# A change to a kernel

A Trainium2 kernel in raw Bass. Each change is traced through the code before it is run; then its result is given, and at the end why.

## The inputs

From the reference program:

~~~python
kernel_name = 'mk_gnn_resnorm_d4_gnn_r64_590b6a'
~~~

The reference program's inputs, by name, type and shape:

~~~text
x: float32 [50000, 256]
src: int32 [25000]
dst: int32 [25000]
edge_type_16: int32 [25000]
edge_type_24: int32 [25000]
edge_weight: float32 [25000]
L0_gnn_W: float32 [256, 512]
L0_gnn_gamma: float32 [256]
L0_gnn_beta: float32 [256]
L1_gnn_W1: float32 [16, 64, 4, 4]
L1_gnn_root1: float32 [256, 256]
L1_gnn_bias1: float32 [256]
L1_gnn_W2: float32 [16, 64, 4, 4]
L1_gnn_root2: float32 [256, 256]
L1_gnn_bias2: float32 [256]
L2_gnn_relation_emb: float32 [24, 256]
L2_gnn_fc_w: float32 [256, 512]
L2_gnn_fc_b: float32 [256]
L3_gnn_W1: float32 [256, 256]
L3_gnn_b1: float32 [256]
L3_gnn_W2: float32 [256, 256]
L3_gnn_b2: float32 [256]
~~~

## The kernel

This version passes the check below. Parts that the changes do not touch are left out, as marked.

~~~python
from contextlib import ExitStack
import numpy as np
import concourse.bass as bass
from concourse import mybir
F32 = mybir.dt.float32
BF16 = mybir.dt.bfloat16
F16 = mybir.dt.float16
I32 = mybir.dt.int32
ALU = mybir.AluOpType
ACT = mybir.ActivationFunctionType
AX = mybir.AxisListType
P = 128
N_NODES, D, N_EDGES = 50000, 256, 25000
TILES = -(-N_NODES // P)
ROWS = TILES * P
RING = 8
# ... lines 17 to 21 left out
ITEMS = ITEM_CHUNKS * P
R1, R2 = 16, 24
GROUP = 32
K3 = 3 * GROUP
# ... lines 26 to 28 left out
OTHER, NODE, KIND, WEIGHT = range(4)
LOAD, STORE, LAST = range(3)
class Graph:
    def __init__(self, sb, name):
        self.meta = sb(f"{name}_meta", [P, ITEMS, 4], F32)
        self.keep = sb(f"{name}_keep", [P, ITEMS], F32)
        self.share = sb(f"{name}_share", [P, ITEMS], F32)
        self.table = sb(f"{name}_table", [1, 3, ITEMS], I32)
        self.groups = sb(f"{name}_groups", [1, 1], I32)
# ... lines 38 to 40 left out
def at(group, offset):
    return group * RING + offset, offset % RING, group + offset // RING
class Phase:
# ... lines 44 to 54 left out
    def sb(self, name, shape, dt):
        return self.ctx.enter_context(self.nc.sbuf_tensor(f"{self.name}_{name}", shape, dt))
    def ps(self, name, shape, dt=F32):
        return self.ctx.enter_context(self.nc.psum_tensor(f"{self.name}_ps_{name}", shape, dt))
# ... lines 59 to 66 left out
def load_groups(eng, graph):
    return eng.value_load(graph.groups[0:1, 0:1], min_val=1, max_val=-(-MAX_ITEMS // RING))
def move_tiles(sp, graph, s, tiles, source, result, target, residual=None, lead=0):
# ... lines 70 to 76 left out
        sp.dma_start(tiles[:, slot, :], source[bass.ds(row, P), :]).then_inc(s["in_x"][slot], 16)
# ... lines 78 to 84 left out
    rows = rows_of(load_regs, LOAD, 0)
    for k in range(RING):
        load(rows[k], k)
    groups = load_groups(sp, graph)
    rows = rows_of(load_regs, LOAD, RING)
    for k in range(lead):
        load(rows[k], k, k + 1)
    with sp.Fori(0, groups) as g:
        rows, next_rows = rows_of(store_regs, STORE, g * RING), rows_of(load_regs, LOAD, (g + 1) * RING + lead)
        for k in range(RING):
            item = g * RING + k
            if lead:
                load(next_rows[k], (k + lead) % RING, item + (lead + 1))
            sp.wait_ge(s["out_ready"], item + 1)
            sp.dma_start(target[bass.ds(rows[k], P), :], result[:, k, :]).then_inc(s["stored"][k], 16)
            if not lead:
                load(next_rows[k], k, item + 1)
    for slot in range(RING):
        sp.wait_ge(s["stored"][slot], (groups + 1) * 16)
        sp.sem_inc(s["passed"], 1)
# ... lines 105 to 111 stand in the diff
        pool.memset(gathered[:, slot, :], 0.0).then_inc(s["g_zeroed"], 1)
    pool.wait_ge(s["g_zeroed"], RING)
    if gathered.shape[2] > D:
        for slot in range(RING):
            pool.memset(gathered[:, slot, D:], 1.0).then_inc(s["g_zeroed"], 1)
        pool.wait_ge(s["g_zeroed"], 2 * RING)
    def gather(item, slot):
        pool.tensor_copy(index[:, slot, :], graph.meta[:, bass.ds(item, 1), OTHER].bitcast(I32))\
            .then_inc(s["index_copied"], 1)
        pool.wait_ge(s["index_copied"], item + 1)
        pool.sem_inc(s["passed"], 1)
        pool.indirect_dma_start(gathered[:, slot, 0:D], None, source[0:N_NODES, :],
                                bass.IndirectOffsetOnAxis(ap=index[:, slot, :], axis=0),
                                bounds_check=limit, oob_is_err=False).then_inc(s["in_g"][slot], 16)
# ... lines 126 to 134 stand in the diff
    for slot in range(extra):
        pool.wait_ge(s[s["g_last"]], groups * RING + slot + 1)
        pool.sem_inc(s["passed"], 1)
        gather((groups + 1) * RING + slot, slot)
    for slot in range(RING):
        pool.wait_ge(s["in_g"][slot], (groups + 1 + (slot < extra)) * 16)
        pool.sem_inc(s["passed"], 1)
def ring_sems(ph, x_done, g_done="g_done", residual=False):
    s = {k: ph.sem(k) for k in ("zeroed", "out_ready", "passed", "g_zeroed", "index_copied")}
    s["in_x"] = [ph.sem(f"in_x{k}") for k in range(RING)]
    s["in_g"] = [ph.pool_dma_sem(f"in_g{k}") for k in range(RING)]
    s["stored"] = [ph.sem(f"stored{k}") for k in range(RING)]
    if residual:
        s["in_res"] = [ph.sem(f"in_res{k}") for k in range(RING)]
        s["res_done"] = ph.sem("res_done")
    s["name"], s["x_done"], s["g_last"] = ph.name, x_done, g_done
# ... lines 151 to 154 left out
    def step(self, instruction):
        self.count += 1
        instruction.then_inc(self.sem, 1)
        self.eng.wait_ge(self.sem, self.count)
# ... lines 159 to 162 left out
        self.iota_kind = sb("iota_kind", [P, K3], F32)
# ... lines 164 to 171 left out
        self.ident = sb("ident", [P, P], F32)
        self.ident_b = sb("ident_b", [P, P], BF16)
        self.before = sb("before", [P, P], BF16)
        self.not_before = sb("not_before", [P, P], BF16)
def make_constants(nc, c):
    with Phase(nc, "const") as ph:
        made, numbered, spared = ph.sem("made"), ph.sem("numbered"), ph.sem("spared")
# ... lines 179 to 228 left out
        s_hot, s_hist, s_start = ph.sem("hot"), ph.sem("hist"), ph.sem("start")
# ... lines 230 to 264 left out
                def make(column, k, sem):
                    for o in range(2):
                        a = dve.snap(column + o * (EC + 1)) if not isinstance(column, int) else column + o * (EC + 1)
                        dve.tensor_scalar(onehot[0:EP, o, k, :], c.iota16[0:EP, :], flat(bucket)[:, bass.ds(a, 1)], None,
                                          ALU.is_equal).then_inc(sem, 1)
# ... lines 270 to 436 left out
def pass_wait(eng, s, sem, value):
    eng.wait_ge(sem, value)
    eng.sem_inc(s["passed"], 1)
def one_hot(dve, c, graph, out, item, weight, sem):
    dve.tensor_scalar(out, c.iota[:, 0:P], graph.meta[:, bass.ds(item, 1), NODE],
                      weight, ALU.is_equal, ALU.mult).then_inc(sem, 1)
class Pair:
    def __init__(self, group, n):
        self.number = group * PAIRS + n
        self.item = group * RING + 2 * n
        self.slot = 2 * n % RING
        self.lap = group + n // PAIRS
        self.both = slice(self.slot, self.slot + 2)
    def each(self):
        return [(self.item + q, self.slot + q) for q in range(2)]
    def wait(self, eng, sem):
        eng.wait_ge(sem, self.number + 1)
    def wait_items(self, eng, sem):
        eng.wait_ge(sem, self.item + 2)
def run_pairs(eng, graph, steps):
    groups = load_groups(eng, graph)
    for n in range(-max(ahead for _, ahead in steps), 0):
        for step, ahead in steps:
# ... lines 460 to 467 left out
        self.sum, self.minus_mean, self.squares, self.sd, self.scale, self.bias = (
            ph.sb(f"{name}_{k}", [P, RING], F32) for k in ("sum", "minus_mean", "squares", "sd", "scale", "bias"))
        self.junk = ph.sb(f"{name}_junk", [P, 2, D], F32)
        self.centred, self.squared, self.rooted, self.scaled, self.shifted = (
            ph.sem(f"{name}_{k}") for k in ("centred", "squared", "rooted", "scaled", "shifted"))
        self.eps = eps
    def centre(self, dve, pair):
        dve.tensor_scalar(self.minus_mean[:, pair.both], self.sum[:, pair.both], -1.0 / D, None, ALU.mult)\
            .then_inc(self.centred, 1)
# ... lines 477 to 484 left out
    def invert(self, dve, pair):
        pair.wait(dve, self.rooted)
        dve.reciprocal(self.scale[:, pair.both], self.sd[:, pair.both]).then_inc(self.scaled, 1)
    def shift(self, dve, pair):
        pair.wait(dve, self.scaled)
        dve.tensor_tensor(self.bias[:, pair.both], self.minus_mean[:, pair.both], self.scale[:, pair.both], ALU.mult)\
            .then_inc(self.shifted, 1)
    def apply(self, act, s, pair, result, values):
        pass_wait(act, s, self.shifted, pair.number + 1)
        for _, k in pair.each():
            act.wait_ge(s["stored"][k], (pair.lap + 1) * 16)
            act.activation(result[:, k, :], values[:, k, :], ACT.Identity, scale=self.scale[:, k:k + 1],
                           bias=self.bias[:, k:k + 1]).then_inc(s["out_ready"], 1)
def mean_layer(nc, c, graph, w, gamma, beta, eps, x_in, x_out):
    with Phase(nc, "l0") as ph:
        x, gathered, agg_t, x_t, products, scaled, shifted, summed, result = (
            ph.sb(k, [P, RING, D], F32) for k in ("x", "gathered", "agg_t", "x_t", "products", "scaled", "shifted",
                                                  "summed", "result"))
        index = ph.sb("index", [P, RING, 1], I32)
        hot = ph.sb("hot", [P, RING, P], F32)
        ps_a = [ph.ps(f"a{k}", [P, 2 * D])[:, 0:D] for k in range(2)]
        ps_x = [ph.ps(f"x{k}", [P, 2 * D])[:, 0:D] for k in range(2)]
        ps_b = [ph.ps(f"b{k}", [P, 2 * D])[:, 0:D] for k in range(4)]
        s = ring_sems(ph, "summed", "a_done")
# ... lines 509 to 520 left out
                def make(pair):
                    for j, k in pair.each():
                        one_hot(dve, c, graph, hot[:, k, :], j, graph.meta[:, bass.ds(j, 1), WEIGHT], s["made"])
# ... lines 524 to 554 left out
                dve.sem_inc(s["acc"], 1)
# ... lines 556 to 561 left out
                def evacuate(pair):
                    for j, k in pair.each():
                        act.wait_ge(s["turned"], j + 1)
                        act.copy(x_t[:, k, :], ps_x[k % 2]).then_inc(s["xt"], 1)
# ... lines 566 to 583 left out
                def turn(pair):
                    for j, k in pair.each():
                        pe.wait_ge(s["in_x"][k], (pair.lap + 1) * 16)
                        for f in range(2):
                            last = pe.transpose(ps_x[k % 2][:, f * P:(f + 1) * P], x[:, k, f * P:(f + 1) * P], c.ident[:])
                        last.then_inc(s["turned"], 1)
# ... lines 590 to 605 left out
        self.st, self.ag, self.dev, self.inv = (ph.sem(f"{name}_{k}") for k in ("st", "ag", "dev", "inv"))
    def moments(self, dve, s, values, j, p):
        dve.bn_stats(self.stats[:, p, :], values).then_inc(self.st, 1)
        pass_wait(dve, s, self.st, j + 1)
        dve.bn_aggr(self.mv[:, p, :], self.stats[:, p, :]).then_inc(self.ag, 1)
    def deviation(self, act, eps, j, p):
        act.wait_ge(self.ag, j + 1)
        act.activation(self.sd[:, p:p + 1], self.mv[:, p, 1:2], ACT.Sqrt, bias=eps[:]).then_inc(self.dev, 1)
    def inverse(self, dve, j, p):
        dve.wait_ge(self.dev, j + 1)
        dve.reciprocal(self.rs[:, p:p + 1], self.sd[:, p:p + 1]).then_inc(self.inv, 1)
    def apply(self, dve, out, values, p):
        return dve.tensor_scalar(out, values, self.mv[:, p, 0:1], self.rs[:, p:p + 1], ALU.subtract, ALU.mult)
def count_edges(nc, c, graph, node_rows):
    HALF = RING // 2
    with Phase(nc, "count") as ph:
        hot = ph.sb("hot", [P, RING, P], BF16)
        kind = ph.sb("kind", [P, RING, R1], BF16)
        window = ph.sb("window", [P, R1, ITEMS], F32)
        total = ph.sb("total", [P, R1, ITEMS], F32)
# ... lines 626 to 633 left out
        s = {k: ph.sem(k) for k in ("made", "counted", "taken", "zeroed", "passed", "turned", "named", "named_out",
                                    "summed", "hot_t", "kind2", "looked", "own", "shared", "chain", "last")}
        row_in = [ph.sem(f"row{h}") for h in range(2)]
        with nc.Block() as block:
# ... lines 638 to 654 left out
                    sp.sem_inc(s["passed"], 1)
# ... lines 656 to 660 left out
                def make(item, half):
                    for q in range(HALF):
                        dve.tensor_scalar(hot[:, half * HALF + q, :], c.iota16[:, 0:P],
                                          graph.meta[:, bass.ds(item + q, 1), NODE], None, ALU.is_equal)
                    kinds(kind[:, half * HALF:(half + 1) * HALF, :], item, HALF).then_inc(s["made"], 1)
# ... lines 666 to 675 left out
                dve.sem_inc(s["passed"], 1)
# ... lines 677 to 682 left out
                    dve.sem_inc(s["passed"], 1)
# ... lines 684 to 718 left out
            def _(pe):
# ... lines 720 to 724 left out
                with pe.Fori(0, groups) as g:
                    for half in range(2):
                        pe.wait_ge(s["made"], g * 2 + half + 1)
                        pe.wait_ge(s["taken"], g * 2 + half + 1)
                        for q in range(HALF):
                            k = half * HALF + q
                            last = pe.matmul(ps_c[half][:, q * R1:(q + 1) * R1], hot[:, k, :], kind[:, k, :],
                                             start=True, stop=True)
                        last.then_inc(s["counted"], 1)
                regs = [pe.alloc_register(f"last{k}") for k in range(RING)]
                pe.wait_ge(s["summed"], 1)
                with pe.Fori(0, (groups + 1) // 2) as pair:
                    for h in range(2):
                        g = pair * 2 + h
                        pe.load(regs, graph.table[0:1, LAST, bass.ds(g * RING, RING)])
                        pass_wait(pe, s, s["hot_t"], g + 1)
                        for k in range(RING):
                            item = pe.snap(regs[k], min_val=0, max_val=ITEMS - 1)
                            last = pe.matmul(ps_e[h][:, k * R1:(k + 1) * R1], hot_t[:, h, k, :],
                                             total[:, :, bass.ds(item, 1)].rearrange("p r k -> p (r k)"), start=True, stop=True)
# ... lines 745 to 1043 stand in the diff
LN_SCALE = 16
class InverseRoot:
    def __init__(self, ph, name):
        self.v = ph.sb(f"{name}_v", [P, 2], F32)
        self.log = ph.sb(f"{name}_log", [P, 2], F32)
        self.y = ph.sb(f"{name}_y", [P, 2], F32)
        self.a = ph.sb(f"{name}_a", [P, 2], F32)
        self.b = ph.sb(f"{name}_b", [P, 2], F32)
        self.root = ph.sb(f"{name}_root", [P, 2], F32)
        self.have_v, self.logged, self.first, self.s_a, self.s_b, self.done = (
            ph.sem(f"{name}_{k}") for k in ("have_v", "logged", "first", "s_a", "s_b", "done"))
    def guess(self, act, shift, j, p):
        act.wait_ge(self.have_v, j + 1)
        act.activation(self.log[:, p:p + 1], self.v[:, p:p + 1], ACT.Ln, scale=float(2 ** LN_SCALE)).then_inc(self.logged, 1)
        act.wait_ge(self.logged, j + 1)
        act.activation(self.y[:, p:p + 1], self.log[:, p:p + 1], ACT.Exp, scale=-0.5, bias=shift[:])\
            .then_inc(self.first, 1)
    def refine(self, dve, j, p):
        y, q = self.y[:, p:p + 1], slice(p, p + 1)
        dve.wait_ge(self.first, j + 1)
# ... lines 1064 to 1068 left out
def attention_hop(nc, c, graph, name, head_w, tail_w, shift, x_in, x_out, residual=None):
    last_hop = residual is not None
    with Phase(nc, name) as ph:
        x = ph.sb("x", [P, RING, D], F32)
        res = ph.sb("res", [P, RING, D], F32) if last_hop else None
        gathered = ph.sb("gathered", [P, RING, D + 1], F32)
        index = ph.sb("index", [P, RING, 1], I32)
        kind = ph.sb("kind", [P, RING, GROUP], F32)
        mask = ph.sb("mask", [P, RING, P], BF16)
        kind_t = ph.sb("kind_t", [GROUP, 2, P], F32)
        x_t = ph.sb("x_t", [P, 2, D], F32)
# ... lines 1080 to 1088 left out
        sums = ph.sb("sums", [P, 4], F32)
# ... lines 1090 to 1094 left out
        squares = ph.sb("squares", [P, D], F32)
        total_sq = ph.sb("total_sq", [P, 2], F32)
        summed = ph.sb("summed", [P, 2, D], F32) if last_hop else None
        result = ph.sb("result", [P, RING, D], F32)
        restart = ph.sb("restart", [P, ITEMS], F32)
        ps_x = ph.ps("x", [P, 2 * D])
        ps_k = ph.ps("k", [P, 2 * D])
        ps_h = ph.ps("h", [P, 2 * D])
        ps_w = ph.ps("w", [P, 2 * D])
# ... lines 1104 to 1111 left out
        inv = InverseRoot(ph, "inv")
        if last_hop:
            s["summed"] = ph.sem("summed")
# ... lines 1115 to 1124 left out
                def make(j, k, lap):
                    dve.tensor_scalar(kind[:, k, :], c.iota[:, 0:GROUP], graph.meta[:, bass.ds(j, 1), KIND], None,
                                      ALU.is_equal)
                    dve.tensor_scalar(mask[:, k, :], c.iota[:, 0:P], graph.meta[:, bass.ds(j, 1), NODE], MASK,
                                      ALU.not_equal, ALU.mult).then_inc(s["made"], 1)
# ... lines 1130 to 1236 left out
                def evacuate(j, k, lap):
                    act.wait_ge(s["turned"], j + 1)
                    act.copy(x_t[:, k % 2, :], ps_x[:, 0:D]).then_inc(s["xt"], 1)
                    act.copy(kind_t[:, k % 2, :], ps_k[0:GROUP, 0:P]).then_inc(s["kt"], 1)
# ... lines 1241 to 1246 left out
                def measure(j, k, lap):
                    act.wait_ge(s["y"], j + 1)
                    act.activation(squares[:], y[:, k % 2, :], ACT.Square, accum_out=total_sq[:, k % 2:k % 2 + 1])\
                        .then_inc(s["squared"], 1)
                    inv.guess(act, shift, j, k % 2)
# ... lines 1252 to 1293 left out
                def transpose(j, k, lap):
                    pe.wait_ge(s["expo"], j + 1)
                    pe.transpose(ps_t[:, 0:P], expo[:, k % 4, 0:P], c.ident[:]).then_inc(s["t_done"], 1)
# ... lines 1297 to 1316 left out
        self.root = [sb(f"root{k}", [P, 2, D], F32) for k in range(2)]
        self.table = [sb(f"blocks{k}", [K3, 4 * D], BF16) for k in range(2)]
        self.bias = [sb(f"l1_bias{k}", [P, D], F32) for k in range(2)]
# ... lines 1320 to 1323 left out
        self.eps = sb("eps", [P, 1], F32)
        self.shift = sb("shift", [P, 1], F32)
# ... lines 1326 to 1401 left out
        def sb(name, shape, dt):
            return ctx.enter_context(nc.sbuf_tensor(name, shape, dt))
# ... lines 1404 to 1448 left out
~~~

## The check

Each version is built for the chip and then run in the instruction-level simulator with its race detector on. The run must end, and the outputs must be finite and agree with the reference within bounds. A version can fail by a data race, a semaphore race, a deadlock, NaN or inf, wrong values, a read of memory that it has not written, or a refusal by the build. The simulator fills memory that was never written with NaN and refuses most reads of bytes that still belong to an earlier tile.

## Change 1, to the kernel above

~~~diff
--- before.py
+++ after.py
@@ -105,7 +105,7 @@
         for sem in (s["in_x"][slot],) if residual is None else (s["in_x"][slot], s["in_res"][slot]):
             sp.wait_ge(sem, (groups + 1 + (slot < lead)) * 16)
             sp.sem_inc(s["passed"], 1)
-def gather_rows(pool, graph, s, index, gathered, source, extra=0):
+def gather_rows(pool, graph, s, index, gathered, source, extra=0, more=None):
     limit = pool.alloc_register(f"limit_{s['name']}")
     pool.reg_mov(limit, N_NODES - 1)
     for slot in range(RING):
@@ -126,9 +126,15 @@
     for k in range(RING):
         gather(k, k)
     groups = load_groups(pool, graph)
+    if more:
+        step, ahead = more
+        for n in range(ahead):
+            step(Pair(0, n))
     with pool.Fori(0, groups) as g:
         for k in range(RING):
             item, slot, _ = at(g, k)
+            if more and k % 2 == 0:
+                step(Pair(g, k // 2 + ahead))
             pool.wait_ge(s[s["g_last"]], item + 1)
             pool.sem_inc(s["passed"], 1)
             gather(item + RING, slot)
@@ -745,299 +751,264 @@
                         last.then_inc(s["looked"], 1)
 def relation_layer(nc, c, graph, name, root, table, bias, eps, x_in, x_out, residual=None):
     with Phase(nc, name) as ph:
-        x = ph.sb("x", [P, RING, D], F32)
-        res = None if residual is None else ph.sb("res", [P, RING, D], F32)
-        gathered = ph.sb("gathered", [P, RING, D], F32)
+        x, gathered, x_t, total, biased, result = (
+            ph.sb(k, [P, RING, D], F32) for k in ("x", "gathered", "x_t", "total", "biased", "result"))
+        res, summed = (None, None) if residual is None else (ph.sb(k, [P, RING, D], F32) for k in ("res", "summed"))
         index = ph.sb("index", [P, RING, 1], I32)
-        hot = ph.sb("hot", [P, 2, P], F32)
+        hot = ph.sb("hot", [P, RING, P], F32)
         kind = ph.sb("kind", [P, RING, K3], BF16)
         first = ph.sb("first", [P, RING], F32)
-        kind_t = ph.sb("kind_t", [K3, 2, P], BF16)
-        x_t = ph.sb("x_t", [P, 2, D], F32)
-        part = ph.sb("part", [P, 4, D], F32)
-        message = ph.sb("message", [P, 2, 2, D], F32)
-        total = ph.sb("total", [P, 2, D], F32)
-        biased = ph.sb("biased", [P, 4, D], F32)
-        summed = ph.sb("summed", [P, 2, D], F32)
-        result = ph.sb("result", [P, RING, D], F32)
-        ps_x = [ph.ps(f"x{k}", [P, 2 * D])[:, 0:D] for k in range(2)]
+        kind_t = ph.sb("kind_t", [K3, RING, P], BF16)
+        part = ph.sb("part", [P, 2, 4, D], F32)
+        message = ph.sb("message", [P, 4, 2, D], F32)
+        ps_x = ph.ps("x", [P, 2, D])
         ps_k = ph.ps("k", [P, 4 * D], BF16)
-        ps_w = ph.ps("w", [P, 4 * D])
-        ps_b = [ph.ps(f"b{k}", [P, 2 * D])[:, 0:D] for k in range(2)]
-        s = ring_sems(ph, "a_done", "multiplied", residual is not None)
-        for k in ("made_kind", "made_hot", "a_done", "xt", "kt", "w_done", "multiplied", "message", "b_done", "total",
-                  "biased"):
+        ps_w = [ph.ps(f"w{k}", [P, 4 * D]) for k in range(2)]
+        ps_b = [ph.ps(f"b{k}", [P, 2, D]) for k in range(2)]
+        s = ring_sems(ph, "turned", "multiplied", residual is not None)
+        for k in ("made_kind", "made_hot", "turned", "xt", "kt", "w_done", "multiplied", "message", "b_done", "total",
+                  "biased", "summed"):
             s[k] = ph.sem(k)
-        norm = OldNorm(ph, s, "norm") if residual is not None else None
+        norm = Norm(ph, "norm", eps) if residual is not None else None
         with nc.Block() as block:
             @block.sync
             def _(sp):
-                move_tiles(sp, graph, s, x, x_in, result, x_out, None if residual is None else (res, residual))
+                move_tiles(sp, graph, s, x, x_in, result, x_out, None if residual is None else (res, residual), lead=4)
             @block.gpsimd
             def _(pool):
-                gather_rows(pool, graph, s, index, gathered, x_in)
+                def add_bias(pair):
+                    for j, k in pair.each():
+                        pool.wait_ge(s["stored"][k], (pair.lap + 1) * 16)
+                        pool.sem_inc(s["passed"], 1)
+                        if residual is None:
+                            pool.wait_ge(s["total"], j + 2)
+                            pool.sem_inc(s["passed"], 1)
+                            pool.tensor_tensor(biased[:, k, :], total[:, k, :], bias[:], ALU.add).then_inc(s["biased"], 1)
+                        else:
+                            pool.wait_ge(s["in_res"][k], (pair.lap + 1) * 16)
+                            pool.sem_inc(s["passed"], 1)
+                            pool.tensor_tensor(biased[:, k, :], res[:, k, :], bias[:], ALU.add).then_inc(s["res_done"], 1)
+                gather_rows(pool, graph, s, index, gathered, x_in, more=(add_bias, 0 if residual is None else 3))
             @block.vector
             def _(dve):
-                def make_kind(j, k, lap):
-                    dve.tensor_scalar(first[:, k:k + 1], graph.keep[:, bass.ds(j, 1)], -1.0, 1.0, ALU.mult, ALU.add)
-                    dve.tensor_scalar(kind[:, k, :], c.iota_kind[:], graph.meta[:, bass.ds(j, 1), KIND], None,
-                                      ALU.is_equal).then_inc(s["made_kind"], 1)
-                def make_hot(j, k, lap):
-                    one_hot(dve, c, graph, hot[:, k % 2, :], j, graph.share[:, bass.ds(j, 1)], s["made_hot"])
-                def multiply(j, k, lap):
-                    dve.wait_ge(s["in_g"][k], (lap + 1) * 16)
-                    dve.wait_ge(s["w_done"], j + 1)
-                    rows = gathered[:, k, :].rearrange("p (b i) -> p i b", i=4).unsqueeze(3).broadcast_to([P, 4, 64, 4])
-                    dve.tensor_tensor(part[:].rearrange("p i (b o) -> p i b o", o=4), rows,
-                                      ps_w[:].rearrange("p (i b o) -> p i b o", i=4, o=4), ALU.mult)\
-                        .then_inc(s["multiplied"], 1)
-                    dve.wait_ge(s["multiplied"], j + 1)
-                    dve.tensor_tensor(message[:, k % 2, :, :], part[:, 0:2, :], part[:, 2:4, :], ALU.add)\
-                        .then_inc(s["message"], 1)
-                def finish(j, k, lap):
-                    p = k % 2
-                    dve.wait_ge(s["b_done"], j + 1)
-                    dve.scalar_tensor_tensor(total[:, p, :], total[:, 1 - p, :], graph.keep[:, bass.ds(j, 1)],
-                                             ps_b[p], ALU.mult, ALU.add).then_inc(s["total"], 1)
-                    make_hot(*at_plus(j, k, lap, 2))
-                    dve.wait_ge(s["total"], j + 1)
-                    dve.tensor_tensor(biased[:, k % 4, :], total[:, p, :], bias[:], ALU.add).then_inc(s["biased"], 1)
-                    if residual is not None:
-                        dve.wait_ge(s["in_res"][k], (lap + 1) * 16)
-                        dve.wait_ge(s["biased"], j + 1)
-                        dve.tensor_tensor(summed[:, p, :], biased[:, k % 4, :], res[:, k, :], ALU.add)\
-                            .then_inc(s["res_done"], 1)
-                        dve.wait_ge(s["res_done"], j + 1)
-                        norm.moments(dve, s, summed[:, p, :], j, p)
-                def normalise(j, k, lap):
-                    norm.inverse(dve, j, k % 2)
-                    dve.wait_ge(s["stored"][k], (lap + 1) * 16)
-                    dve.wait_ge(norm.inv, j + 1)
-                    norm.apply(dve, result[:, k, :], summed[:, k % 2, :], k % 2).then_inc(s["out_ready"], 1)
+                def make_kind(pair):
+                    dve.tensor_scalar(first[:, pair.both], graph.keep[:, bass.ds(pair.item, 2)], -1.0, 1.0, ALU.mult, ALU.add)
+                    for j, k in pair.each():
+                        dve.tensor_scalar(kind[:, k, :], c.iota_kind[:], graph.meta[:, bass.ds(j, 1), KIND], None,
+                                          ALU.is_equal).then_inc(s["made_kind"], 1)
+                def make_hot(pair):
+                    for j, k in pair.each():
+                        one_hot(dve, c, graph, hot[:, k, :], j, graph.share[:, bass.ds(j, 1)], s["made_hot"])
+                def multiply(pair):
+                    if not isinstance(pair.number, int) or pair.number > 0:
+                        pass_wait(dve, s, s["message"], pair.item)
+                    for j, k in pair.each():
+                        dve.wait_ge(s["in_g"][k], (pair.lap + 1) * 16)
+                        dve.wait_ge(s["w_done"], j + 1)
+                        rows = gathered[:, k, :].rearrange("p (b i) -> p i b", i=4).unsqueeze(3).broadcast_to([P, 4, 64, 4])
+                        dve.tensor_tensor(part[:, k % 2].rearrange("p i (b o) -> p i b o", o=4), rows,
+                                          ps_w[k % 2][:].rearrange("p (i b o) -> p i b o", i=4, o=4), ALU.mult)\
+                            .then_inc(s["multiplied"], 1)
+                def add_parts(pair):
+                    for j, k in pair.each():
+                        dve.wait_ge(s["multiplied"], j + 1)
+                        dve.tensor_tensor(message[:, k % 4], part[:, k % 2, 0:2, :], part[:, k % 2, 2:4, :], ALU.add)\
+                            .then_inc(s["message"], 1)
+                def add_up(pair):
+                    pass_wait(dve, s, s["b_done"], pair.number + 1)
+                    for j, k in pair.each():
+                        dve.wait_ge(s["total"], j + 1)
+                        dve.scalar_tensor_tensor(total[:, k, :], total[:, (k - 1) % RING, :],
+                                                 graph.keep[:, bass.ds(j, 1)], ps_b[k // 2 % 2][:, k % 2, :],
+                                                 ALU.mult, ALU.add).then_inc(s["total"], 1)
+                def add_residual(pair):
+                    pass_wait(dve, s, s["res_done"], pair.item + 2)
+                    for j, k in pair.each():
+                        dve.wait_ge(s["total"], j + 2)
+                        dve.scalar_tensor_tensor(summed[:, k, :], total[:, k, :], 1.0, biased[:, k, :], ALU.mult, ALU.add,
+                                                 accum_out=norm.sum[:, k:k + 1]).then_inc(s["summed"], 1)
+                def centre(pair):
+                    pair.wait_items(dve, s["summed"])
+                    norm.centre(dve, pair)
                 dve.memset(total[:], 0.0).then_inc(s["zeroed"], 1)
                 dve.memset(result[:], 0.0).then_inc(s["zeroed"], 1)
                 dve.wait_ge(s["zeroed"], 2)
-                groups = load_groups(dve, graph)
-                for k in range(RING):
-                    make_kind(*at(0, k))
-                make_hot(*at(0, 0))
-                make_hot(*at(0, 1))
-                multiply(*at(0, 0))
-                multiply(*at(0, 1))
-                finish(*at(0, 0))
-                with dve.Fori(0, groups) as g:
-                    for k in range(RING):
-                        multiply(*at(g, k + 2))
-                        finish(*at(g, k + 1))
-                        if residual is not None:
-                            normalise(*at(g, k))
-                        make_kind(*at(g + 1, k))
+                dve.sem_inc(s["total"], 1)
+                if residual is None:
+                    run_pairs(dve, graph, ((add_up, 1), (multiply, 3), (make_hot, 3), (add_parts, 3), (make_kind, 6)))
+                else:
+                    run_pairs(dve, graph, ((add_up, 1), (multiply, 3), (add_residual, 1), (make_hot, 3), (add_parts, 3),
+                                           (lambda p: norm.invert(dve, p), 0), (make_kind, 6),
+                                           (lambda p: norm.shift(dve, p), 0), (centre, 1)))
             @block.scalar
             def _(act):
-                def evacuate(j, k, lap):
-                    act.wait_ge(s["a_done"], j + 1)
-                    act.copy(kind_t[:, k % 2, :], ps_k[0:K3, 0:P]).then_inc(s["kt"], 1)
-                    act.activation(x_t[:, k % 2, :], ps_x[k % 2], ACT.Copy, scale=first[:, k:k + 1])\
-                        .then_inc(s["xt"], 1)
-                groups = load_groups(act, graph)
-                evacuate(*at(0, 0))
-                evacuate(*at(0, 1))
-                evacuate(*at(0, 2))
-                if residual is not None:
-                    norm.deviation(act, eps, 0, 0)
-                with act.Fori(0, groups) as g:
-                    for k in range(RING):
-                        j = g * RING + k
-                        evacuate(*at(g, k + 3))
-                        if residual is not None:
-                            norm.deviation(act, eps, j + 1, (k + 1) % 2)
-                        else:
-                            act.wait_ge(s["stored"][k], (g + 1) * 16)
-                            act.wait_ge(s["biased"], j + 1)
-                            act.activation(result[:, k, :], biased[:, k % 4, :], ACT.Relu).then_inc(s["out_ready"], 1)
+                def evacuate(pair):
+                    pair.wait(act, s["turned"])
+                    act.copy(kind_t[:, pair.both, :], ps_k[0:K3, 0:2 * P].rearrange("p (k n) -> p k n", n=P))\
+                        .then_inc(s["kt"], 1)
+                    for j, k in pair.each():
+                        act.activation(x_t[:, k, :], ps_x[:, k % 2, :], ACT.Copy, scale=first[:, k:k + 1])\
+                            .then_inc(s["xt"], 1)
+                def relu(pair):
+                    for j, k in pair.each():
+                        act.wait_ge(s["stored"][k], (pair.lap + 1) * 16)
+                        act.wait_ge(s["biased"], j + 1)
+                        act.activation(result[:, k, :], biased[:, k, :], ACT.Relu).then_inc(s["out_ready"], 1)
+                if residual is None:
+                    run_pairs(act, graph, ((evacuate, 5), (relu, 0)))
+                else:
+                    run_pairs(act, graph, ((lambda p: norm.spread(act, p, summed), 0), (evacuate, 5),
+                                           (lambda p: norm.apply(act, s, p, result, summed), 0)))
             @block.tensor
             def _(pe):
-                def turn(j, k, lap):
-                    pe.wait_ge(s["made_kind"], j + 1)
-                    pe.transpose(ps_k[0:K3, 0:P], kind[:, k, :], c.ident_b[:])
-                    pe.wait_ge(s["in_x"][k], (lap + 1) * 16)
-                    for f in range(2):
-                        last = pe.transpose(ps_x[k % 2][:, f * P:(f + 1) * P], x[:, k, f * P:(f + 1) * P], c.ident[:])
-                    last.then_inc(s["a_done"], 1)
-                def blocks(j, k, lap):
-                    pe.wait_ge(s["kt"], j + 1)
-                    if not isinstance(j, int) or j > 0:
-                        pe.wait_ge(s["multiplied"], j)
-                    for h in range(2):
-                        last = pe.matmul(ps_w[:, h * 2 * D:(h + 1) * 2 * D], kind_t[:, k % 2, :],
-                                         table[:, h * 2 * D:(h + 1) * 2 * D], start=True, stop=True)
-                    last.then_inc(s["w_done"], 1)
-                def products(j, k, lap):
-                    pe.wait_ge(s["made_hot"], j + 1)
-                    pe.wait_ge(s["xt"], j + 1)
-                    for f in range(2):
-                        pe.matmul(ps_b[k % 2], x_t[:, k % 2, f * P:(f + 1) * P], root[:, f, :], start=(f == 0), stop=False)
-                    pe.wait_ge(s["message"], j + 1)
-                    for i in range(2):
-                        last = pe.matmul(ps_b[k % 2], hot[:, k % 2, :], message[:, k % 2, i, :], start=False, stop=(i == 1))
+                def turn(pair):
+                    if not isinstance(pair.number, int) or pair.number > 0:
+                        pe.wait_ge(s["xt"], pair.item)
+                    for j, k in pair.each():
+                        pe.wait_ge(s["made_kind"], j + 1)
+                        pe.transpose(ps_k[0:K3, k % 2 * P:(k % 2 + 1) * P], kind[:, k, :], c.ident_b[:])
+                        pe.wait_ge(s["in_x"][k], (pair.lap + 1) * 16)
+                        for f in range(2):
+                            last = pe.transpose(ps_x[:, k % 2, f * P:(f + 1) * P], x[:, k, f * P:(f + 1) * P], c.ident[:])
+                    last.then_inc(s["turned"], 1)
+                def blocks(pair):
+                    pair.wait(pe, s["kt"])
+                    for j, k in pair.each():
+                        if not isinstance(pair.number, int) or pair.number > 0:
+                            pe.wait_ge(s["multiplied"], j - 1)
+                        for h in range(2):
+                            last = pe.matmul(ps_w[k % 2][:, h * 2 * D:(h + 1) * 2 * D], kind_t[:, k, :],
+                                             table[:, h * 2 * D:(h + 1) * 2 * D], start=True, stop=True)
+                        last.then_inc(s["w_done"], 1)
+                def products(pair):
+                    pair.wait_items(pe, s["made_hot"])
+                    pair.wait_items(pe, s["message"])
+                    for j, k in pair.each():
+                        sums = ps_b[k // 2 % 2][:, k % 2, :]
+                        for f in range(2):
+                            pe.matmul(sums, x_t[:, k, f * P:(f + 1) * P], root[:, f, :], start=(f == 0), stop=False)
+                        for i in range(2):
+                            last = pe.matmul(sums, hot[:, k, :], message[:, k % 4, i, :], start=False, stop=(i == 1))
                     last.then_inc(s["b_done"], 1)
-                groups = load_groups(pe, graph)
-                turn(*at(0, 0))
-                blocks(*at(0, 0))
-                turn(*at(0, 1))
-                products(*at(0, 0))
-                blocks(*at(0, 1))
-                turn(*at(0, 2))
-                with pe.Fori(0, groups) as g:
-                    for k in range(RING):
-                        products(*at(g, k + 1))
-                        blocks(*at(g, k + 2))
-                        turn(*at(g, k + 3))
-def at_plus(j, k, lap, more):
-    return j + more, (k + more) % RING, lap + (k + more) // RING
+                run_pairs(pe, graph, ((products, 2), (turn, 5), (blocks, 4)))
 def interaction_layer(nc, c, graph, w1, w2, bias, eps, x_in, x_out):
     with Phase(nc, "l3") as ph:
-        x = ph.sb("x", [P, RING, D], F32)
-        gathered = ph.sb("gathered", [P, RING, D], F32)
+        x, gathered, agg_t, x_t, mix_t, biased, leaky, summed, result = (
+            ph.sb(k, [P, RING, D], F32) for k in ("x", "gathered", "agg_t", "x_t", "mix_t", "biased", "leaky", "summed",
+                                                  "result"))
         index = ph.sb("index", [P, RING, 1], I32)
-        hot = ph.sb("hot", [P, 2, P], F32)
-        agg_t = ph.sb("agg_t", [P, 2, D], F32)
-        mix_t = ph.sb("mix_t", [P, 2, D], F32)
-        x_t = ph.sb("x_t", [P, 2, D], F32)
-        biased = ph.sb("biased", [P, 2, D], F32)
-        leaky = ph.sb("leaky", [P, 2, D], F32)
-        squares = ph.sb("squares", [P, D], F32)
-        length = ph.sb("length", [P, 3, 2], F32)
-        summed = ph.sb("summed", [P, 2, D], F32)
-        result = ph.sb("result", [P, RING, D], F32)
+        hot = ph.sb("hot", [P, RING, P], F32)
+        squares = ph.sb("squares", [P, 2, D], F32)
+        square_sum, length, guarded, inverse = (ph.sb(k, [P, RING], F32) for k in ("square_sum", "length", "guarded",
+                                                                                   "inverse"))
         ps_a = [ph.ps(f"a{k}", [P, 2 * D])[:, 0:D] for k in range(2)]
         ps_x = [ph.ps(f"x{k}", [P, 2 * D])[:, 0:D] for k in range(2)]
-        ps_b = [ph.ps(f"b{k}", [P, 2 * D])[:, 0:D] for k in range(2)]
-        s = ring_sems(ph, "summed")
-        for k in ("made", "a_done", "g_done", "acc", "xt", "mix", "b_done", "biased", "leaky", "squared", "rooted",
+        ps_b = [ph.ps(f"b{k}", [P, 2 * D])[:, 0:D] for k in range(4)]
+        s = ring_sems(ph, "summed", "a_done")
+        for k in ("made", "turned", "a_done", "acc", "xt", "mix", "b_done", "biased", "leaky", "squared", "rooted",
                   "guarded", "inverted", "summed"):
             s[k] = ph.sem(k)
-        norm = OldNorm(ph, s, "norm")
+        norm = Norm(ph, "norm", eps)
         with nc.Block() as block:
             @block.sync
             def _(sp):
-                move_tiles(sp, graph, s, x, x_in, result, x_out)
+                move_tiles(sp, graph, s, x, x_in, result, x_out, lead=2)
             @block.gpsimd
             def _(pool):
-                gather_rows(pool, graph, s, index, gathered, x_in)
+                gather_rows(pool, graph, s, index, gathered, x_in, extra=2)
             @block.vector
             def _(dve):
-                def make(j, k, lap):
-                    one_hot(dve, c, graph, hot[:, k % 2, :], j, graph.meta[:, bass.ds(j, 1), WEIGHT], s["made"])
-                def accumulate(j, k, lap):
-                    p = k % 2
-                    dve.wait_ge(s["a_done"], j + 1)
-                    dve.scalar_tensor_tensor(agg_t[:, p, :], agg_t[:, 1 - p, :], graph.keep[:, bass.ds(j, 1)], ps_a[p],
-                                             ALU.mult, ALU.add).then_inc(s["acc"], 1)
-                    make(*at_plus(j, k, lap, 2))
-                    dve.wait_ge(s["xt"], j + 1)
-                    dve.wait_ge(s["acc"], j + 1)
-                    dve.scalar_tensor_tensor(mix_t[:, p, :], x_t[:, p, :], 1.0, agg_t[:, p, :], ALU.add, ALU.mult)\
-                        .then_inc(s["mix"], 1)
-                def activate(j, k, lap):
-                    p = k % 2
-                    dve.wait_ge(s["b_done"], j + 1)
-                    dve.tensor_tensor(biased[:, p, :], ps_b[p], bias[:], ALU.add).then_inc(s["biased"], 1)
-                    dve.wait_ge(s["biased"], j + 1)
-                    dve.scalar_tensor_tensor(leaky[:, p, :], biased[:, p, :], 0.2, biased[:, p, :], ALU.mult, ALU.max)\
-                        .then_inc(s["leaky"], 1)
-                def add(j, k, lap):
-                    p = k % 2
-                    dve.wait_ge(s["rooted"], j + 1)
-                    dve.tensor_scalar(length[:, 1, p:p + 1], length[:, 1, p:p + 1], 1e-12, None, ALU.max)\
+                def make(pair):
+                    for j, k in pair.each():
+                        one_hot(dve, c, graph, hot[:, k, :], j, graph.meta[:, bass.ds(j, 1), WEIGHT], s["made"])
+                def accumulate(pair):
+                    for j, k in pair.each():
+                        pass_wait(dve, s, s["a_done"], j + 1)
+                        dve.wait_ge(s["acc"], j + 1)
+                        dve.scalar_tensor_tensor(agg_t[:, k, :], agg_t[:, (k - 1) % RING, :],
+                                                 graph.keep[:, bass.ds(j, 1)], ps_a[k % 2], ALU.mult, ALU.add)\
+                            .then_inc(s["acc"], 1)
+                        one_hot(dve, c, graph, hot[:, (k + 2) % RING, :], j + 2, graph.meta[:, bass.ds(j + 2, 1), WEIGHT],
+                                s["made"])
+                def mix(pair):
+                    pair.wait_items(dve, s["xt"])
+                    for j, k in pair.each():
+                        dve.wait_ge(s["acc"], j + 2)
+                        dve.scalar_tensor_tensor(mix_t[:, k, :], x_t[:, k, :], 1.0, agg_t[:, k, :], ALU.add, ALU.mult)\
+                            .then_inc(s["mix"], 1)
+                def activate(pair):
+                    for j, k in pair.each():
+                        dve.wait_ge(s["b_done"], j + 1)
+                        dve.tensor_tensor(biased[:, k, :], ps_b[k % 4], bias[:], ALU.add).then_inc(s["biased"], 1)
+                    for j, k in pair.each():
+                        dve.wait_ge(s["biased"], j + 1)
+                        dve.scalar_tensor_tensor(leaky[:, k, :], biased[:, k, :], 0.2, biased[:, k, :], ALU.mult, ALU.max)\
+                            .then_inc(s["leaky"], 1)
+                def guard(pair):
+                    pair.wait(dve, s["rooted"])
+                    dve.tensor_scalar(guarded[:, pair.both], length[:, pair.both], 1e-12, None, ALU.max)\
                         .then_inc(s["guarded"], 1)
-                    dve.wait_ge(s["guarded"], j + 1)
-                    dve.reciprocal(length[:, 2, p:p + 1], length[:, 1, p:p + 1]).then_inc(s["inverted"], 1)
-                    dve.wait_ge(s["inverted"], j + 1)
-                    dve.scalar_tensor_tensor(summed[:, p, :], leaky[:, p, :], length[:, 2, p:p + 1], x[:, k, :],
-                                             ALU.mult, ALU.add).then_inc(s["summed"], 1)
-                    dve.wait_ge(s["summed"], j + 1)
-                    norm.moments(dve, s, summed[:, p, :], j, p)
-                def normalise(j, k, lap):
-                    norm.inverse(dve, j, k % 2)
-                    dve.wait_ge(s["stored"][k], (lap + 1) * 16)
-                    dve.wait_ge(norm.inv, j + 1)
-                    norm.apply(dve, result[:, k, :], summed[:, k % 2, :], k % 2).then_inc(s["out_ready"], 1)
+                def invert(pair):
+                    pair.wait(dve, s["guarded"])
+                    dve.reciprocal(inverse[:, pair.both], guarded[:, pair.both]).then_inc(s["inverted"], 1)
+                def add(pair):
+                    pair.wait(dve, s["inverted"])
+                    for j, k in pair.each():
+                        dve.scalar_tensor_tensor(summed[:, k, :], leaky[:, k, :], inverse[:, k:k + 1], x[:, k, :],
+                                                 ALU.mult, ALU.add, accum_out=norm.sum[:, k:k + 1]).then_inc(s["summed"], 1)
+                def centre(pair):
+                    pair.wait_items(dve, s["summed"])
+                    norm.centre(dve, pair)
                 dve.memset(agg_t[:], 0.0).then_inc(s["zeroed"], 1)
                 dve.memset(result[:], 0.0).then_inc(s["zeroed"], 1)
                 dve.wait_ge(s["zeroed"], 2)
-                groups = load_groups(dve, graph)
-                make(*at(0, 0))
-                make(*at(0, 1))
-                accumulate(*at(0, 0))
-                accumulate(*at(0, 1))
-                activate(*at(0, 0))
-                accumulate(*at(0, 2))
-                activate(*at(0, 1))
-                add(*at(0, 0))
-                with dve.Fori(0, groups) as g:
-                    for k in range(RING):
-                        accumulate(*at(g, k + 3))
-                        activate(*at(g, k + 2))
-                        add(*at(g, k + 1))
-                        normalise(*at(g, k))
+                dve.sem_inc(s["acc"], 1)
+                make(Pair(0, 0))
+                run_pairs(dve, graph, ((guard, 1), (mix, 3), (invert, 1), (activate, 2), (add, 1),
+                                       (lambda p: norm.invert(dve, p), 0), (lambda p: norm.shift(dve, p), 0),
+                                       (accumulate, 5), (centre, 1)))
             @block.scalar
             def _(act):
-                def evacuate(j, k, lap):
-                    act.wait_ge(s["a_done"], j + 1)
-                    act.copy(x_t[:, k % 2, :], ps_x[k % 2]).then_inc(s["xt"], 1)
-                def measure(j, k, lap):
-                    p = k % 2
-                    act.wait_ge(s["leaky"], j + 1)
-                    act.activation(squares[:], leaky[:, p, :], ACT.Square, accum_out=length[:, 0, p:p + 1])\
-                        .then_inc(s["squared"], 1)
-                    act.wait_ge(s["squared"], j + 1)
-                    act.activation(length[:, 1, p:p + 1], length[:, 0, p:p + 1], ACT.Sqrt).then_inc(s["rooted"], 1)
-                groups = load_groups(act, graph)
-                evacuate(*at(0, 0))
-                evacuate(*at(0, 1))
-                measure(*at(0, 0))
-                evacuate(*at(0, 2))
-                measure(*at(0, 1))
-                norm.deviation(act, eps, 0, 0)
-                with act.Fori(0, groups) as g:
-                    for k in range(RING):
-                        evacuate(*at(g, k + 3))
-                        measure(*at(g, k + 2))
-                        norm.deviation(act, eps, g * RING + k + 1, (k + 1) % 2)
+                def evacuate(pair):
+                    for j, k in pair.each():
+                        act.wait_ge(s["turned"], j + 1)
+                        act.copy(x_t[:, k, :], ps_x[k % 2]).then_inc(s["xt"], 1)
+                def measure(pair):
+                    for j, k in pair.each():
+                        act.wait_ge(s["leaky"], j + 1)
+                        act.activation(squares[:, k % 2, :], leaky[:, k, :], ACT.Square, accum_out=square_sum[:, k:k + 1])\
+                            .then_inc(s["squared"], 1)
+                    pair.wait_items(act, s["squared"])
+                    act.activation(length[:, pair.both], square_sum[:, pair.both], ACT.Sqrt).then_inc(s["rooted"], 1)
+                run_pairs(act, graph, ((lambda p: norm.spread(act, p, summed), 0), (measure, 2), (evacuate, 4),
+                                       (lambda p: norm.apply(act, s, p, result, summed), 0)))
             @block.tensor
             def _(pe):
-                def gather_sum(j, k, lap):
-                    pe.wait_ge(s["in_g"][k], (lap + 1) * 16)
-                    pe.wait_ge(s["made"], j + 1)
-                    for f in range(2):
-                        last = pe.matmul(ps_a[k % 2][:, f * P:(f + 1) * P], gathered[:, k, f * P:(f + 1) * P],
-                                         hot[:, k % 2, :], start=True, stop=True)
-                    last.then_inc(s["g_done"], 1)
-                    pe.wait_ge(s["in_x"][k], (lap + 1) * 16)
-                    for f in range(2):
-                        last = pe.transpose(ps_x[k % 2][:, f * P:(f + 1) * P], x[:, k, f * P:(f + 1) * P], c.ident[:])
-                    last.then_inc(s["a_done"], 1)
-                def product(j, k, lap):
-                    pe.wait_ge(s["acc"], j + 1)
-                    pe.wait_ge(s["xt"], j + 1)
-                    for i in range(2):
-                        pe.matmul(ps_b[k % 2], x_t[:, k % 2, i * P:(i + 1) * P], w1[:, i, :], start=(i == 0), stop=False)
-                    pe.wait_ge(s["mix"], j + 1)
-                    for i in range(2):
-                        last = pe.matmul(ps_b[k % 2], mix_t[:, k % 2, i * P:(i + 1) * P], w2[:, i, :], start=False,
-                                         stop=(i == 1))
-                    last.then_inc(s["b_done"], 1)
-                groups = load_groups(pe, graph)
-                gather_sum(*at(0, 0))
-                gather_sum(*at(0, 1))
-                product(*at(0, 0))
-                gather_sum(*at(0, 2))
-                product(*at(0, 1))
-                with pe.Fori(0, groups) as g:
-                    for k in range(RING):
-                        gather_sum(*at(g, k + 3))
-                        product(*at(g, k + 2))
+                def gather_sum(pair):
+                    for j, k in pair.each():
+                        pe.wait_ge(s["in_g"][k], (pair.lap + 1) * 16)
+                        pe.wait_ge(s["made"], j + 1)
+                        for f in range(2):
+                            last = pe.matmul(ps_a[k % 2][:, f * P:(f + 1) * P], gathered[:, k, f * P:(f + 1) * P],
+                                             hot[:, k, :], start=True, stop=True)
+                        last.then_inc(s["a_done"], 1)
+                def turn(pair):
+                    for j, k in pair.each():
+                        pe.wait_ge(s["in_x"][k], (pair.lap + 1) * 16)
+                        for f in range(2):
+                            last = pe.transpose(ps_x[k % 2][:, f * P:(f + 1) * P], x[:, k, f * P:(f + 1) * P], c.ident[:])
+                        last.then_inc(s["turned"], 1)
+                def product(pair):
+                    pair.wait_items(pe, s["xt"])
+                    for j, k in pair.each():
+                        for i in range(2):
+                            pe.matmul(ps_b[k % 4], x_t[:, k, i * P:(i + 1) * P], w1[:, i, :], start=(i == 0), stop=False)
+                        pe.wait_ge(s["mix"], j + 1)
+                        for i in range(2):
+                            last = pe.matmul(ps_b[k % 4], mix_t[:, k, i * P:(i + 1) * P], w2[:, i, :], start=False,
+                                             stop=(i == 1))
+                        last.then_inc(s["b_done"], 1)
+                run_pairs(pe, graph, ((product, 3), (turn, 4), (gather_sum, 5)))
 MASK = -1e30
 FLOOR = -1e29
 TINY = 1e-24
~~~

### Trace

1. Diff in order.
   - `gather_rows` gains `more`: a GpSimd step per pair, run `ahead` pairs early, before `gather(item + RING, slot)`.
   - `relation_layer` buffers: x_t, total, biased, summed, hot and kind_t become 8-slot rings; part gets 2 slots and message 4.
   - PSUM there: ps_x one tile `[P, 2, D]`, ps_k, two ps_w, two ps_b.
   - `ring_sems(ph, "turned", "multiplied", ...)` replaces `"a_done"` as x_done; `move_tiles` gets `lead=4`.
   - The bias add moves to GpSimd. DVE, ACT and PE go through `run_pairs`.
   - `interaction_layer`: rings, ps_b of four, x_done "summed", g_last "a_done", `lead=2`, `extra=2`, Norm for OldNorm.
   - `at_plus` goes.

2. PSUM for the relation layer. ps_x is 2*256*4 = 2048 B, one bank. ps_k is 1024*2 = 2048 B, one bank. Each ps_w is 4096 B, two banks, so four. Each ps_b is 2048 B, so two. The total is 8 of 8. Each ps_w matmul writes 512 fp32 columns, one bank. In l3, 2+2+4 tiles of 512 fp32 are 8 banks. Both fit.

3. Operands of the new GpSimd step: `tensor_tensor(biased[:, k, :], total[:, k, :], bias[:], ALU.add)` has only SBUF operands, and so has the `res` form. GpSimd may not touch PSUM (the Trainium skill, "PSUM — Partial Sum Buffer"), and nothing here does. `total`, `res` and `bias` are written before it under waits on total or in_res.

4. Does PE overwrite ps_k or ps_x while ACT reads it? `turn(pair)` waits `xt >= pair.item`. ACT issues the kt copy of a pair before its two xt activations. For pair 5 the wait is xt >= 10, after both activations of pair 4. The kt copy of pair 4 is earlier in ACT's strict FIFO queue, and the passing kernel also publishes an earlier write through a later increment in `make` of the attention hop. PE's reuse of both banks comes after the reads.

5. part and message rings. `multiply` of pair p waits message >= 2p before overwriting either part slot. message has 4 slots: `add_parts` of pair p overwrites pair p-2. On DVE, `add_up` runs 1 ahead before `add_parts` 3 ahead in each trip, so at trip n it has seen b_done for pair n+1, exactly pair (n+3)-2. PE's read is finished. The ps_b bank of pair p is taken again at p+2. `products` of p+2 waits message through item 2p+5. DVE issues `add_parts(p+2)` at trip p-1, after `add_up(p)` in the same trip. That bank reuse is covered as well.

6. GpSimd lookahead with residual: `ahead` = 3. The prologue adds pairs 0, 1 and 2 on lap 0, waiting stored and in_res >= 16. At k=0 pair 3 follows; at k=2 pair 4 waits stored[0], stored[1] >= 32, meaning items 0 and 1 stored. SP needs res_done >= item+5 for its early residual load: item 0 needs 5 and has 6 from the prologue. Item 4 needs 9, which takes pair 4, and that needs only items 0 and 1 stored. These counts move forward in item units.

7. Units of the new x_done. `move_tiles` calls `load(rows[k], k, k + 1)` for k < lead, then `load(next_rows[k], (k + lead) % RING, item + (lead + 1))`. The body of `load` is left out, but its third argument is plainly an item count: slot k was used by item k, hence k+1. In l3 the x_done is "summed", incremented once per item. The function receives no unit parameter, and neither does `s`.

8. What does "turned" count in the relation layer? In its `turn`, `last.then_inc(s["turned"], 1)` stands after the `for j, k` loop, once per pair. The consumer agrees: `pair.wait(act, s["turned"])` waits number + 1. So turned is n after n pairs, or 2n items. l3's `turn` has the increment inside the item loop, but there turned is not x_done. The removed code incremented a_done once per item, so its unit matched.

9. SP by hand in the relation layer, with turned in pairs:
   - Initial loads: items 0..7.
   - Lead loads: items 8..11 with thresholds 1, 2, 3, 4. Pairs 0..3 cover items 0..7, so all four pass.
   - Item 0: loads item 12 into slot 4, threshold 5. Pair 4 (items 8, 9) is turned in PE's prologue, so it passes.
   - Item 1: loads item 13, threshold 6. Pair 5 (items 10, 11) is loaded, so it passes.
   - Item 2: loads item 14, threshold 7. Pair 6 (items 12, 13) is loaded, so it can pass.
   - Item 3: loads item 15 into slot (3+4)%8 = 7, threshold 3+5 = 8. Turned = 8 needs pair 7, items 14 and 15.

10. PE on the other side: `turn` of pair 7 has j=15, k=7, lap = 1, and waits `in_x[7] >= 32`. The initial load of item 7 gives 16; the other 16 comes from the load of item 15, the one SP holds back. `last` is issued only after that wait, so turned stays at 7. SP waits for 8 and PE waits for in_x[7] = 32.

11. Can a left-out line of `load` close this? It would have to halve the threshold, yet l3 uses the same function with a per-item "summed" and `lead=2`, where halving would free x slots too early. The call sites and l3's use point to a plain comparison. Could a short graph avoid the point? It lies in the very first group (g=0, k=3), and groups is at least 1. SP reaches it on every schedule.

12. Does slack elsewhere supply the count? Only `turn` increments turned. The sole other route to in_x[7] is a load on SP's own queue, behind the blocked wait. There is no escape.

13. l3 briefly. `lead=2` loads item i+10 after summed reaches i+3. GpSimd `extra=2` waits a_done per item and closes with `(groups + 1 + (slot < extra)) * 16`. `make(Pair(0, 0))` gives hot 0 and 1, and `accumulate` makes item j+2. PE `gather_sum` at 5 ahead can use them one pair at a time. Nothing surfaces here, and the relation layer fails regardless.

14. Weighing: buffers, banks and operands show no refusal, and the traced ring reuses are ordered. The pair-counted turned against item-counted thresholds stops the first relation layer at item 3, certain on every schedule, before any output can be compared. The forecast is a hang, with SP on turned >= 8 and PE on in_x[7] >= 32.

Verdict before the run: it deadlocks (chance of passing: 5 in 100).

### Result

The version deadlocked.

~~~text
DeadlockException: Deadlock detected!
simulate(): machine quiescent with 13 timeline(s) still parked — deadlock:
  Core 0: PE waits for SP, SP waits for PE.
  The program has branches, so an instruction said to be still to come may never run.
  Core 0: PE is stuck at I-4801 (Matmult, kernel.py:872): l1a_in_x7 (Sem210) is 16 and must be >= 32. SP I-3699 (DMACopy, kernel.py:77) would add 16, but comes 1 instruction after I-12214, where SP is stuck.
  Core 0: SP is stuck at I-12214 (FusedRegOps, just before kernel.py:77): l1a_turned (Sem229) is 7 and must be >= 8. PE I-4726 (Matmult, kernel.py:872) adds 1 on each pass of its loop, and PE is stuck in that loop at I-4801; 3 more instructions would add to it.
  Core 0: ACT is stuck at I-4545 (TensorCopy, kernel.py:847): l1a_turned (Sem229) is 7 an
~~~

## Trying a fix

Steps 7 to 10 found this fault. SP's line shows l1a_turned (Sem229) at 7, needing 8; PE's shows l1a_in_x7 (Sem210) at 16, needing 32. ACT's line, cut off, also shows turned at 7. The slip is the per-pair increment under SP's item-counted thresholds.

~~~diff
--- before.py
+++ after.py
@@ -844,5 +844,5 @@
             def _(act):
                 def evacuate(pair):
-                    pair.wait(act, s["turned"])
+                    pair.wait_items(act, s["turned"])
                     act.copy(kind_t[:, pair.both, :], ps_k[0:K3, 0:2 * P].rearrange("p (k n) -> p k n", n=P))\
                         .then_inc(s["kt"], 1)
@@ -871,5 +871,5 @@
                         for f in range(2):
                             last = pe.transpose(ps_x[:, k % 2, f * P:(f + 1) * P], x[:, k, f * P:(f + 1) * P], c.ident[:])
-                    last.then_inc(s["turned"], 1)
+                        last.then_inc(s["turned"], 1)
                 def blocks(pair):
                     pair.wait(pe, s["kt"])
~~~

Item 15 now needs eight turned items, which pairs 0 to 3 supply without item 15, so the cycle opens. `wait_items` keeps ACT off `ps_x` and `ps_k` until both items are turned; leaving `pair.wait` there would let it read too early. Buffers do not change. The remaining risk is a fault in `add_bias`, the left-out norm steps or the l3 rings that the deadlock hid; the printed ring reuses look ordered. Chance of passing: 85 in 100.

The patched version passed the check.

The run met no deadlock and no race in the simulator; the patched version was not run on a chip. The patch cures the fault and keeps the pair regrouping. ACT still reads only after both items of its pair are turned. The two hunks ran together, so the pass proves neither alone.

## Why change 1 failed

The deciding rule comes from the code: every consumer's threshold must be stated in the unit in which the producer increments. Before the change, `a_done` rose once per item and its waits counted items, so they agreed.

A chip would be harmed too. The waits form a cycle that no timing breaks, and the Trainium skill's "Debugging Trainium Hangs" lists unsatisfiable semaphore waits as a cause of hangs. No chip run is shown.

The trace in hindsight. The forecast was right, and by the true cause; steps 8 to 10 decided it.
Step 3 is false in "`total`, `res` and `bias` are written before it under waits on total or in_res": those waits cover `total` and `res` only. `bias` is a layer argument whose loading lines are left out.
Steps 7, 9 and 11 inferred the left-out body of `load`; the stuck wait bears out the plain comparison. Step 6 is false in "that needs only items 0 and 1 stored": pair 4 also waits `in_res[0]` and `in_res[1]` at 32, and GpSimd reaches it only after the `multiplied` waits and gathers of k=0 and k=1. Step 6's `res_done` thresholds rest on the same left-out body, and step 9's prologue on left-out lines of `run_pairs`. The deadlock came before most of the rest; the patched version keeps those parts unchanged and passed.

To carry over. When a loop is regrouped from items to pairs and a semaphore is handed to a shared helper, find whether the producer increments once per item or once per pair and compare that count with every consumer's threshold, running the helper's lookahead until a load and the increment it waits for meet.
